# A change to a kernel

A Trainium2 kernel in Tile for eight cores. Each change is traced through the code before it is run; then its result is given, and at the end why.

## The kernel

This version passes the check below.

~~~python
import math
import concourse.bass as bass
from concourse import mybir
BF = mybir.dt.bfloat16
F32 = mybir.dt.float32
U16 = mybir.dt.uint16
U32 = mybir.dt.uint32
ACT = mybir.ActivationFunctionType
OP = mybir.AluOpType
AX = mybir.AxisListType
LAMBDA_INIT = 0.8 - 0.6 * math.exp(-0.3 * (2 - 1))
EPS = 1e-5
ALL8 = ("core_a", "core_b", "hbm")
C_GELU = math.sqrt(2.0 / math.pi)
TMIN = 2.0 ** -6
def input_shard_spec():
    return {
        "L0_attn_x": (None, ALL8, None),
        "L0_ffn_w_gating": (None, None, ALL8),
        "L0_ffn_w_linear": (ALL8, None),
    }
def kernel(tc, ins, outs):
    nc = tc.nc
    x = ins["L0_attn_x"]
    wqkv = ins["L0_attn_Wqkv"]
    wproj = ins["L0_attn_Wproj"]
    wg = ins["L0_ffn_w_gating"]
    wl = ins["L0_ffn_w_linear"]
    out = outs[0]
    with (
        tc.sbuf_pool(name="cst", bufs=1) as cp,
        tc.sbuf_pool(name="wrk", bufs=3) as wp,
        tc.psum_pool(name="ps", bufs=2) as pp,
    ):
        pid = nc.gpsimd.partition_id()
        x_sb = cp.tile([128, 256], BF, name="x_sb")
        nc.sync.dma_start(out=x_sb[:], in_=x[0])
        wcat = cp.tile([128, 768], BF, name="wcat")
        nc.sync.dma_start(
            out=wcat[:, 0:512].rearrange("p (g t f) -> p g t f", g=2, t=2),
            in_=wg.rearrange("g (t p) f -> p g t f", p=128),
        )
        nc.sync.dma_start(out=wcat[:, 512:768], in_=wl[:, :])
        wqkv_sb = cp.tile([128, 2, 768], BF, name="wqkv_sb")
        nc.scalar.dma_start(out=wqkv_sb[:], in_=wqkv.rearrange("(t p) f -> p t f", p=128))
        lam_sb = cp.tile([128, 4, 8], BF, name="lam_sb")
        for i, nm in enumerate(["L0_attn_lambda_q1", "L0_attn_lambda_q2", "L0_attn_lambda_k1", "L0_attn_lambda_k2"]):
            nc.gpsimd.dma_start(out=lam_sb[:, i, :], in_=ins[nm][:].partition_broadcast(128))
        wproj_sb = cp.tile([128, 2, 256], BF, name="wproj_sb")
        nc.scalar.dma_start(out=wproj_sb[:], in_=wproj.rearrange("(t p) f -> p t f", p=128))
        ident = cp.tile([128, 128], BF, name="ident")
        nc.gpsimd.memset(ident[:], 0.0)
        nc.gpsimd.affine_select(out=ident[:], in_=ident[:], compare_op=OP.not_equal, fill=1.0,
                                base=0, pattern=[[-1, 128]], channel_multiplier=1)
        nhalf = cp.tile([128, 16], F32, name="nhalf")
        nc.gpsimd.memset(nhalf[:], -0.5)
        v_sb = cp.tile([128, 8, 2, 17], BF, name="v_sb")
        nc.vector.memset(v_sb[:], 1.0)
        wq_pad = cp.tile([128, 2, 4, 32], BF, name="wq_pad")
        wk_pad = cp.tile([128, 2, 4, 32], BF, name="wk_pad")
        nc.vector.memset(wq_pad[:], 0.0)
        nc.vector.memset(wk_pad[:], 0.0)
        wv = cp.tile([128, 2, 32], BF, name="wv")
        every_x = cp.tile([128, 8, 256], BF, name="every_x")
        wall = cp.tile([128, 8, 768], BF, name="wall")
        groups = [[0, 1, 2, 3], [4, 5, 6], [7]]
        dall = [cp.tile([128, len(g), 8, 32], BF, name=f"dall{i}") for i, g in enumerate(groups)]
        every_y = cp.tile([128, 8, 256], BF, name="every_y")
        def quant(dst, src, n, tag, eng=nc.vector):
            e = wp.tile([128, n], U16, name=tag + "e", bufs=1)
            eng.tensor_scalar(out=e[:], in0=src.bitcast(U16), scalar1=0x7F80, scalar2=None, op0=OP.bitwise_and)
            m = wp.tile([128, n], BF, name=tag + "m", bufs=1)
            eng.tensor_scalar(out=m[:], in0=e[:].bitcast(BF), scalar1=TMIN, scalar2=24.0, op0=OP.max, op1=OP.mult)
            s = wp.tile([128, n], BF, name=tag + "s", bufs=1)
            eng.tensor_tensor(out=s[:], in0=src, in1=m[:], op=OP.add)
            eng.tensor_tensor(out=dst, in0=s[:], in1=m[:], op=OP.subtract)
        with tc.collective(
            replica_groups=[list(range(8))],
            shared_outs=[every_x[:], wall[:], every_y[:]] + [d[:] for d in dall],
            sems=3 + len(groups),
        ) as cc:
            sems = cc.sems
            st = cp.tile([128, 6], F32, name="st")
            nc.vector.bn_stats(out=st[:], in_=x_sb[:])
            mv = cp.tile([128, 2], F32, name="mv")
            nc.vector.bn_aggr(out=mv[:], in_=st[:])
            ve = cp.tile([128, 1], F32, name="ve")
            nc.vector.tensor_scalar(out=ve[:], in0=mv[:, 1:2], scalar1=EPS, scalar2=None, op0=OP.add)
            rstd = cp.tile([128, 1], F32, name="rstd")
            nc.gpsimd.tensor_tensor(out=rstd[:], in0=ve[:], in1=nhalf[:, 0:1], op=OP.pow)
            xn = cp.tile([128, 256], F32, name="xn")
            nc.vector.tensor_scalar(out=xn[:], in0=x_sb[:], scalar1=mv[:, 0:1], scalar2=rstd[:],
                                    op0=OP.subtract, op1=OP.mult)
            xnb = cp.tile([128, 256], BF, name="xnb")
            nc.vector.tensor_copy(out=xnb[:], in_=xn[:])
            pt = pp.tile([128, 2, 128], BF, name="pt", tag="mi")
            for t in range(2):
                nc.tensor.transpose(out=pt[:, t, :], in_=xnb[:, t * 128:(t + 1) * 128], identity=ident[:])
            xnT = cp.tile([128, 256], BF, name="xnT")
            nc.vector.tensor_copy(out=xnT[:], in_=pt[:].rearrange("p a b -> p (a b)"))
            cc.remote_dma_broadcast_einops(every_x[:], xnT[:], remote_sem=sems[0], repeat="R p f -> S p R f")
            wq8 = cp.tile([128, 768], BF, name="wq8")
            quant(wq8[:], wcat[:], 768, "wq")
            cc.remote_dma_broadcast_einops(wall[:], wq8[:], remote_sem=sems[1], repeat="R p f -> S p R f")
            for dst, base in ((wq_pad, 0), (wk_pad, 128)):
                for t in range(2):
                    nc.gpsimd.tensor_copy(
                        out=dst[:, :, 2 * t:2 * t + 2, 0:8],
                        in_=wqkv_sb[:, :, bass.ds(pid * 16 + (base + 256 * t), 16)].rearrange("p k (h d) -> p k h d", h=2),
                    )
            nc.gpsimd.tensor_copy(out=wv[:], in_=wqkv_sb[:, :, bass.ds(pid * 32 + 512, 32)])
            xe = cp.tile([128, 256], U32, name="xe")
            nc.vector.tensor_scalar(out=xe[:], in0=xn[:].bitcast(U32), scalar1=0x7F800000, scalar2=None, op0=OP.bitwise_and)
            xm = cp.tile([128, 256], F32, name="xm")
            nc.vector.tensor_scalar(out=xm[:], in0=xe[:].bitcast(F32), scalar1=TMIN, scalar2=24.0, op0=OP.max, op1=OP.mult)
            xs = cp.tile([128, 256], BF, name="xs")
            nc.vector.tensor_tensor(out=xs[:], in0=xn[:], in1=xm[:], op=OP.add)
            xq = cp.tile([128, 256], BF, name="xq")
            nc.vector.tensor_tensor(out=xq[:], in0=xs[:], in1=xm[:], op=OP.subtract)
            pt2 = pp.tile([128, 2, 128], BF, name="pt2", tag="mi")
            for t in range(2):
                nc.tensor.transpose(out=pt2[:, t, :], in_=xq[:, t * 128:(t + 1) * 128], identity=ident[:])
            xqT = cp.tile([128, 2, 128], BF, name="xqT")
            nc.vector.tensor_copy(out=xqT[:], in_=pt2[:])
            lp = cp.tile([128, 2, 8], F32, name="lp")
            nc.vector.tensor_tensor(out=lp[:], in0=lam_sb[:, 0:2, :], in1=lam_sb[:, 2:4, :], op=OP.mult)
            ls = cp.tile([128, 2], F32, name="ls")
            nc.vector.reduce_sum(out=ls[:], in_=lp[:], axis=AX.X)
            le = cp.tile([128, 2], F32, name="le")
            nc.scalar.activation(out=le[:], in_=ls[:], func=ACT.Exp)
            nlam = cp.tile([128, 1], F32, name="nlam")
            nc.vector.tensor_tensor(out=nlam[:], in0=le[:, 1:2], in1=le[:, 0:1], op=OP.subtract)
            nc.vector.tensor_scalar(out=nlam[:], in0=nlam[:], scalar1=-LAMBDA_INIT, scalar2=None, op0=OP.add)
            cc.wait_inc(sems[0], 16, acquire=[every_x[:]])
            qT = cp.tile([128, 1024], BF, name="qT")
            kT = cp.tile([128, 1024], BF, name="kT")
            ex = every_x[:].rearrange("p r (t f) -> p r t f", t=2)
            for (r0, r1) in ((0, 2), (2, 4), (4, 8)):
                n = (r1 - r0) * 128
                ps = pp.tile([128, 2, 512], F32, name="ps", tag="S")
                for qk, w in enumerate((wq_pad, wk_pad)):
                    for t in range(2):
                        nc.tensor.matmul(ps[:, qk, 0:n], lhsT=w[:, t].rearrange("p a b -> p (a b)"),
                                         rhs=ex[:, r0:r1, t, :], start=(t == 0), stop=(t == 1))
                nc.scalar.copy(out=qT[:, r0 * 128:r1 * 128], in_=ps[:, 0, 0:n])
                nc.vector.tensor_copy(out=kT[:, r0 * 128:r1 * 128], in_=ps[:, 1, 0:n])
                pv = pp.tile([128, 4, 32], F32, name="pv", tag="mi")
                for r in range(r0, r1):
                    for t in range(2):
                        nc.tensor.matmul(pv[:, r - r0, :], lhsT=ex[:, r, t, :], rhs=wv[:, t, :],
                                         start=(t == 0), stop=(t == 1))
                nc.vector.tensor_copy(out=v_sb[:, r0:r1, :, 0:16],
                                      in_=pv[:, 0:r1 - r0, :].rearrange("p r (h d) -> p r h d", h=2))
            blocks = [(i, j) for i in range(8) for j in [i] + list(range(i))]
            acc = {}
            first = {}
            def emit_group(gi):
                g = groups[gi]
                n = len(g)
                a = acc[gi]
                rec = wp.tile([128, n * 4], F32, name="rec", tag="rec", bufs=2)
                nc.vector.reciprocal(out=rec[:], in_=a[:, 0:n * 4, 16])
                A = wp.tile([128, n * 4, 16], F32, name="A", tag="A", bufs=2)
                nc.vector.tensor_tensor(out=A[:], in0=a[:, 0:n * 4, 0:16],
                                        in1=rec[:].unsqueeze(2).to_broadcast([128, n * 4, 16]), op=OP.mult)
                Av = A[:].rearrange("p (n t h) d -> p n t (h d)", n=n, t=2)
                df = wp.tile([128, n * 2, 16], F32, name="df", tag="df", bufs=2)
                nc.vector.scalar_tensor_tensor(out=df[:].rearrange("p (n h) d -> p n (h d)", n=n), in0=Av[:, :, 1, :],
                                               scalar=nlam[:], in1=Av[:, :, 0, :], op0=OP.mult, op1=OP.add)
                sq = wp.tile([128, n * 2, 16], F32, name="sq", tag="sq", bufs=2)
                nc.vector.tensor_tensor(out=sq[:], in0=df[:], in1=df[:], op=OP.mult)
                ss = wp.tile([128, n * 2], F32, name="ss", tag="ss", bufs=2)
                nc.vector.reduce_sum(out=ss[:], in_=sq[:], axis=AX.X)
                k = 1.0 / (1.0 - LAMBDA_INIT) ** 2
                nc.vector.tensor_scalar(out=ss[:], in0=ss[:], scalar1=k / 16.0, scalar2=k * EPS, op0=OP.mult, op1=OP.add)
                rr = wp.tile([128, n * 2], F32, name="rr", tag="rr", bufs=2)
                nc.gpsimd.tensor_tensor(out=rr[:], in0=ss[:], in1=nhalf[:, 0:n * 2], op=OP.pow)
                dn = wp.tile([128, n * 32], BF, name="dn", tag=f"dn{gi}", bufs=1)
                nc.vector.tensor_tensor(out=dn[:].rearrange("p (m d) -> p m d", d=16), in0=df[:],
                                        in1=rr[:].unsqueeze(2).to_broadcast([128, n * 2, 16]), op=OP.mult)
                cc.remote_dma_broadcast_einops(dall[gi][:], dn[:].rearrange("p (n f) -> p n f", n=n), remote_sem=sems[3 + gi],
                                               repeat="R p n f -> S p n R f")
            def attn_units(lo, hi):
                for u in range(lo, hi):
                    blk = blocks[u * 4:(u + 1) * 4]
                    for p in range(2):
                        su = pp.tile([128, 2, 4, 128], F32, name="su", tag="S")
                        for bi, (i, j) in enumerate(blk):
                            for h in range(2):
                                r = 32 * (2 * p + h)
                                nc.tensor.matmul(su[:, h, bi, :], lhsT=kT[r:r + 8, j * 128:(j + 1) * 128],
                                                 rhs=qT[r:r + 8, i * 128:(i + 1) * 128], start=True, stop=True)
                        pr = wp.tile([128, 2, 4, 128], BF, name="pr", tag="pr", bufs=4)
                        nc.scalar.activation(out=pr[:], in_=su[:], func=ACT.Exp, scale=1.0 / math.sqrt(8.0))
                        for bi, (i, j) in enumerate(blk):
                            if i == j:
                                nc.gpsimd.affine_select(out=pr[:, :, bi, :], in_=pr[:, :, bi, :], compare_op=OP.is_ge,
                                                        fill=0.0, base=0, pattern=[[0, 2], [1, 128]], channel_multiplier=-1)
                        for bi, (i, j) in enumerate(blk):
                            gi = [k for k, g in enumerate(groups) if i in g][0]
                            if gi not in acc:
                                acc[gi] = pp.tile([128, 28, 17], F32, name="acc", tag="acc")
                            for h in range(2):
                                m = (i - groups[gi][0]) * 4 + 2 * p + h
                                nc.tensor.matmul(acc[gi][:, m, :], lhsT=pr[:, h, bi, :], rhs=v_sb[:, j, h, :],
                                                 start=(gi not in first), stop=(j == max(i - 1, 0)),
                                                 skip_group_check=True)
                                first[gi] = True
                    for gi, g in enumerate(groups):
                        if blk and any(b == (g[-1], max(g[-1] - 1, 0)) for b in blk):
                            emit_group(gi)
            attn_units(0, 5)
            cc.wait_inc(sems[1], 16, acquire=[wall[:]])
            gu = cp.tile([128, 2, 8, 128], BF, name="gu")
            for c in range(4):
                pg = pp.tile([128, 2, 2, 128], F32, name="pg", tag="mi")
                for hh in range(2):
                    for g in range(2):
                        for t in range(2):
                            nc.tensor.matmul(pg[:, g, hh, :],
                                             lhsT=wall[:, 2 * c + hh, (g * 2 + t) * 128:(g * 2 + t + 1) * 128],
                                             rhs=xqT[:, t, :], start=(t == 0), stop=(t == 1))
                nc.vector.tensor_copy(out=gu[:, :, 2 * c:2 * c + 2, :], in_=pg[:])
            gg = gu[:, 0].rearrange("p a b -> p (a b)")
            uu = gu[:, 1].rearrange("p a b -> p (a b)")
            act = cp.tile([128, 1024], BF, name="act")
            actq = cp.tile([128, 1024], BF, name="actq")
            s1 = cp.tile([128, 1024], F32, name="s1")
            nc.gpsimd.tensor_tensor(out=s1[:], in0=gg, in1=gg, op=OP.mult)
            nc.vector.tensor_scalar(out=s1[:], in0=s1[:], scalar1=0.044715, scalar2=1.0, op0=OP.mult, op1=OP.add)
            s2 = cp.tile([128, 1024], F32, name="s2")
            nc.vector.tensor_tensor(out=s2[:], in0=s1[:], in1=gg, op=OP.mult)
            th = cp.tile([128, 1024], F32, name="th")
            nc.scalar.activation(out=th[:], in_=s2[:], func=ACT.Tanh, scale=C_GELU)
            ge = cp.tile([128, 1024], BF, name="ge")
            nc.vector.scalar_tensor_tensor(out=ge[:], in0=th[:], scalar=1.0, in1=gg, op0=OP.add, op1=OP.mult)
            nc.vector.scalar_tensor_tensor(out=act[:], in0=ge[:], scalar=0.5, in1=uu, op0=OP.mult, op1=OP.mult)
            quant(actq[:], act[:], 1024, "aq")
            po = pp.tile([128, 256], F32, name="po", tag="mi")
            for k in range(8):
                nc.tensor.matmul(po[:], lhsT=actq[:, k * 128:(k + 1) * 128], rhs=wall[:, k, 512:768],
                                 start=(k == 0), stop=(k == 7))
            ff = cp.tile([128, 256], BF, name="ff")
            nc.vector.tensor_copy(out=ff[:], in_=po[:])
            yy = cp.tile([128, 256], BF, name="yy")
            nc.vector.tensor_tensor(out=yy[:], in0=ff[:], in1=x_sb[:], op=OP.add)
            cc.remote_dma_broadcast_einops(every_y[:], yy[:], remote_sem=sems[2], repeat="R p f -> S p R f")
            attn_units(5, 9)
            cc.wait_inc(sems[2], 16, acquire=[every_y[:]])
            for gi, g in enumerate(groups):
                cc.wait_inc(sems[3 + gi], 16, acquire=[dall[gi][:]])
                for ii, i in enumerate(g):
                    pd = pp.tile([128, 2, 128], BF, name="pd", tag="mi")
                    for t in range(2):
                        nc.tensor.transpose(out=pd[:, t, :], in_=dall[gi][:, ii, 4 * t:4 * t + 4, :].rearrange("p a b -> p (a b)"),
                                            identity=ident[:])
                    dT = wp.tile([128, 2, 128], BF, name="dT", tag="dT", bufs=2)
                    nc.vector.tensor_copy(out=dT[:], in_=pd[:])
                    pf = pp.tile([128, 256], F32, name="pf", tag="mi")
                    for t in range(2):
                        nc.tensor.matmul(pf[:], lhsT=dT[:, t, :], rhs=wproj_sb[:, t, :], start=(t == 0), stop=(t == 1))
                    fo = wp.tile([128, 256], BF, name="fo", tag="fo", bufs=3)
                    nc.vector.tensor_tensor(out=fo[:], in0=pf[:], in1=every_y[:, i, :], op=OP.add)
                    nc.sync.dma_start(out=out[0, i * 128:(i + 1) * 128, :], in_=fo[:])
~~~

## The check

Each version is built for the chip and then run in the instruction-level simulator with its race detector on. The run must end, and the outputs must be finite and agree with the reference within bounds. A version can fail by a data race, a semaphore race, a deadlock, NaN or inf, wrong values, a read of memory that it has not written, or a refusal by the build. The simulator fills memory that was never written with NaN and refuses most reads of bytes that still belong to an earlier tile. Tile gives a tile its slot at its first write; tiles of one tag take their slots in the order in which the code first writes them, while other ready work may be reordered; a deadlock over slots is found when the kernel is built.

## Change 1, to the kernel above

~~~diff
--- before.py
+++ after.py
@@ -45,7 +45,7 @@
         nc.scalar.dma_start(out=wqkv_sb[:], in_=wqkv.rearrange("(t p) f -> p t f", p=128))
         lam_sb = cp.tile([128, 4, 8], BF, name="lam_sb")
         for i, nm in enumerate(["L0_attn_lambda_q1", "L0_attn_lambda_q2", "L0_attn_lambda_k1", "L0_attn_lambda_k2"]):
-            nc.gpsimd.dma_start(out=lam_sb[:, i, :], in_=ins[nm][:].partition_broadcast(128))
+            nc.sync.dma_start(out=lam_sb[:, i, :], in_=ins[nm][:].partition_broadcast(128))
         wproj_sb = cp.tile([128, 2, 256], BF, name="wproj_sb")
         nc.scalar.dma_start(out=wproj_sb[:], in_=wproj.rearrange("(t p) f -> p t f", p=128))
         ident = cp.tile([128, 128], BF, name="ident")
@@ -64,44 +64,41 @@
         every_x = cp.tile([128, 8, 256], BF, name="every_x")
         wall = cp.tile([128, 8, 768], BF, name="wall")
         groups = [[0, 1, 2, 3], [4, 5, 6], [7]]
+        steps = [1, 2, 3, 4, 4, 4, 4, 3, 3, 4, 4]
         dall = [cp.tile([128, len(g), 8, 32], BF, name=f"dall{i}") for i, g in enumerate(groups)]
         every_y = cp.tile([128, 8, 256], BF, name="every_y")
-        def quant(dst, src, n, tag, eng=nc.vector):
-            e = wp.tile([128, n], U16, name=tag + "e", bufs=1)
-            eng.tensor_scalar(out=e[:], in0=src.bitcast(U16), scalar1=0x7F80, scalar2=None, op0=OP.bitwise_and)
-            m = wp.tile([128, n], BF, name=tag + "m", bufs=1)
-            eng.tensor_scalar(out=m[:], in0=e[:].bitcast(BF), scalar1=TMIN, scalar2=24.0, op0=OP.max, op1=OP.mult)
-            s = wp.tile([128, n], BF, name=tag + "s", bufs=1)
-            eng.tensor_tensor(out=s[:], in0=src, in1=m[:], op=OP.add)
-            eng.tensor_tensor(out=dst, in0=s[:], in1=m[:], op=OP.subtract)
-        with tc.collective(
-            replica_groups=[list(range(8))],
-            shared_outs=[every_x[:], wall[:], every_y[:]] + [d[:] for d in dall],
-            sems=3 + len(groups),
-        ) as cc:
+        SC = 1.0 / math.sqrt(8.0)
+        KR = 1.0 / (1.0 - LAMBDA_INIT) ** 2
+        with (
+            tc.collective(
+                replica_groups=[list(range(8))],
+                shared_outs=[every_x[:], wall[:], every_y[:]] + [d[:] for d in dall],
+                sems=3 + len(groups),
+            ) as cc,
+            tc.manual_schedule(),
+        ):
             sems = cc.sems
+            V = nc.vector
             st = cp.tile([128, 6], F32, name="st")
-            nc.vector.bn_stats(out=st[:], in_=x_sb[:])
+            V.bn_stats(out=st[:], in_=x_sb[:])
             mv = cp.tile([128, 2], F32, name="mv")
-            nc.vector.bn_aggr(out=mv[:], in_=st[:])
+            V.bn_aggr(out=mv[:], in_=st[:])
             ve = cp.tile([128, 1], F32, name="ve")
-            nc.vector.tensor_scalar(out=ve[:], in0=mv[:, 1:2], scalar1=EPS, scalar2=None, op0=OP.add)
+            V.tensor_scalar(out=ve[:], in0=mv[:, 1:2], scalar1=EPS, scalar2=None, op0=OP.add)
             rstd = cp.tile([128, 1], F32, name="rstd")
             nc.gpsimd.tensor_tensor(out=rstd[:], in0=ve[:], in1=nhalf[:, 0:1], op=OP.pow)
-            xn = cp.tile([128, 256], F32, name="xn")
-            nc.vector.tensor_scalar(out=xn[:], in0=x_sb[:], scalar1=mv[:, 0:1], scalar2=rstd[:],
-                                    op0=OP.subtract, op1=OP.mult)
             xnb = cp.tile([128, 256], BF, name="xnb")
-            nc.vector.tensor_copy(out=xnb[:], in_=xn[:])
-            pt = pp.tile([128, 2, 128], BF, name="pt", tag="mi")
+            V.tensor_scalar(out=xnb[:], in0=x_sb[:], scalar1=mv[:, 0:1], scalar2=rstd[:],
+                            op0=OP.subtract, op1=OP.mult)
+            pt = pp.tile([128, 2, 128], BF, name="pt", tag="A", bufs=1)
             for t in range(2):
                 nc.tensor.transpose(out=pt[:, t, :], in_=xnb[:, t * 128:(t + 1) * 128], identity=ident[:])
+            xn = cp.tile([128, 256], F32, name="xn")
+            V.tensor_scalar(out=xn[:], in0=x_sb[:], scalar1=mv[:, 0:1], scalar2=rstd[:],
+                            op0=OP.subtract, op1=OP.mult)
             xnT = cp.tile([128, 256], BF, name="xnT")
-            nc.vector.tensor_copy(out=xnT[:], in_=pt[:].rearrange("p a b -> p (a b)"))
+            V.tensor_copy(out=xnT[:], in_=pt[:].rearrange("p a b -> p (a b)"))
             cc.remote_dma_broadcast_einops(every_x[:], xnT[:], remote_sem=sems[0], repeat="R p f -> S p R f")
-            wq8 = cp.tile([128, 768], BF, name="wq8")
-            quant(wq8[:], wcat[:], 768, "wq")
-            cc.remote_dma_broadcast_einops(wall[:], wq8[:], remote_sem=sems[1], repeat="R p f -> S p R f")
             for dst, base in ((wq_pad, 0), (wk_pad, 128)):
                 for t in range(2):
                     nc.gpsimd.tensor_copy(
@@ -109,156 +106,249 @@
                         in_=wqkv_sb[:, :, bass.ds(pid * 16 + (base + 256 * t), 16)].rearrange("p k (h d) -> p k h d", h=2),
                     )
             nc.gpsimd.tensor_copy(out=wv[:], in_=wqkv_sb[:, :, bass.ds(pid * 32 + 512, 32)])
+            wqe = cp.tile([128, 768], U16, name="wqe")
+            wqm = cp.tile([128, 768], BF, name="wqm")
+            wqs = cp.tile([128, 768], BF, name="wqs")
+            wq8 = cp.tile([128, 768], BF, name="wq8")
             xe = cp.tile([128, 256], U32, name="xe")
-            nc.vector.tensor_scalar(out=xe[:], in0=xn[:].bitcast(U32), scalar1=0x7F800000, scalar2=None, op0=OP.bitwise_and)
             xm = cp.tile([128, 256], F32, name="xm")
-            nc.vector.tensor_scalar(out=xm[:], in0=xe[:].bitcast(F32), scalar1=TMIN, scalar2=24.0, op0=OP.max, op1=OP.mult)
             xs = cp.tile([128, 256], BF, name="xs")
-            nc.vector.tensor_tensor(out=xs[:], in0=xn[:], in1=xm[:], op=OP.add)
             xq = cp.tile([128, 256], BF, name="xq")
-            nc.vector.tensor_tensor(out=xq[:], in0=xs[:], in1=xm[:], op=OP.subtract)
-            pt2 = pp.tile([128, 2, 128], BF, name="pt2", tag="mi")
+            lp = cp.tile([128, 2, 8], F32, name="lp")
+            ls = cp.tile([128, 2], F32, name="ls")
+            le = cp.tile([128, 2], F32, name="le")
+            nlam = cp.tile([128, 1], F32, name="nlam")
+            V.tensor_scalar(out=wqe[:], in0=wcat[:].bitcast(U16), scalar1=0x7F80, scalar2=None, op0=OP.bitwise_and)
+            V.tensor_scalar(out=xe[:], in0=xn[:].bitcast(U32), scalar1=0x7F800000, scalar2=None, op0=OP.bitwise_and)
+            V.tensor_scalar(out=wqm[:], in0=wqe[:].bitcast(BF), scalar1=TMIN, scalar2=24.0, op0=OP.max, op1=OP.mult)
+            V.tensor_scalar(out=xm[:], in0=xe[:].bitcast(F32), scalar1=TMIN, scalar2=24.0, op0=OP.max, op1=OP.mult)
+            V.tensor_tensor(out=wqs[:], in0=wcat[:], in1=wqm[:], op=OP.add)
+            V.tensor_tensor(out=xs[:], in0=xn[:], in1=xm[:], op=OP.add)
+            V.tensor_tensor(out=wq8[:], in0=wqs[:], in1=wqm[:], op=OP.subtract)
+            cc.remote_dma_broadcast_einops(wall[:], wq8[:], remote_sem=sems[1], repeat="R p f -> S p R f")
+            V.tensor_tensor(out=xq[:], in0=xs[:], in1=xm[:], op=OP.subtract)
+            V.tensor_tensor(out=lp[:], in0=lam_sb[:, 0:2, :], in1=lam_sb[:, 2:4, :], op=OP.mult)
+            pt2 = pp.tile([128, 2, 128], BF, name="pt2", tag="A", bufs=1)
             for t in range(2):
                 nc.tensor.transpose(out=pt2[:, t, :], in_=xq[:, t * 128:(t + 1) * 128], identity=ident[:])
+            V.reduce_sum(out=ls[:], in_=lp[:], axis=AX.X)
+            nc.scalar.activation(out=le[:], in_=ls[:], func=ACT.Exp)
             xqT = cp.tile([128, 2, 128], BF, name="xqT")
-            nc.vector.tensor_copy(out=xqT[:], in_=pt2[:])
-            lp = cp.tile([128, 2, 8], F32, name="lp")
-            nc.vector.tensor_tensor(out=lp[:], in0=lam_sb[:, 0:2, :], in1=lam_sb[:, 2:4, :], op=OP.mult)
-            ls = cp.tile([128, 2], F32, name="ls")
-            nc.vector.reduce_sum(out=ls[:], in_=lp[:], axis=AX.X)
-            le = cp.tile([128, 2], F32, name="le")
-            nc.scalar.activation(out=le[:], in_=ls[:], func=ACT.Exp)
-            nlam = cp.tile([128, 1], F32, name="nlam")
-            nc.vector.tensor_tensor(out=nlam[:], in0=le[:, 1:2], in1=le[:, 0:1], op=OP.subtract)
-            nc.vector.tensor_scalar(out=nlam[:], in0=nlam[:], scalar1=-LAMBDA_INIT, scalar2=None, op0=OP.add)
+            V.tensor_copy(out=xqT[:], in_=pt2[:])
+            V.tensor_tensor(out=nlam[:], in0=le[:, 1:2], in1=le[:, 0:1], op=OP.subtract)
+            V.tensor_scalar(out=nlam[:], in0=nlam[:], scalar1=-LAMBDA_INIT, scalar2=None, op0=OP.add)
             cc.wait_inc(sems[0], 16, acquire=[every_x[:]])
             qT = cp.tile([128, 1024], BF, name="qT")
             kT = cp.tile([128, 1024], BF, name="kT")
             ex = every_x[:].rearrange("p r (t f) -> p r t f", t=2)
-            for (r0, r1) in ((0, 2), (2, 4), (4, 8)):
+            def qk_proj(r0, r1, on_act):
                 n = (r1 - r0) * 128
-                ps = pp.tile([128, 2, 512], F32, name="ps", tag="S")
+                ps = pp.tile([128, 2, 256], F32, name="ps", tag="B", bufs=1)
                 for qk, w in enumerate((wq_pad, wk_pad)):
                     for t in range(2):
                         nc.tensor.matmul(ps[:, qk, 0:n], lhsT=w[:, t].rearrange("p a b -> p (a b)"),
                                          rhs=ex[:, r0:r1, t, :], start=(t == 0), stop=(t == 1))
-                nc.scalar.copy(out=qT[:, r0 * 128:r1 * 128], in_=ps[:, 0, 0:n])
-                nc.vector.tensor_copy(out=kT[:, r0 * 128:r1 * 128], in_=ps[:, 1, 0:n])
-                pv = pp.tile([128, 4, 32], F32, name="pv", tag="mi")
-                for r in range(r0, r1):
+                if on_act:
+                    nc.scalar.copy(out=qT[:, r0 * 128:r1 * 128], in_=ps[:, 0, 0:n])
+                else:
+                    V.tensor_copy(out=qT[:, r0 * 128:r1 * 128], in_=ps[:, 0, 0:n])
+                V.tensor_copy(out=kT[:, r0 * 128:r1 * 128], in_=ps[:, 1, 0:n])
+            def v_proj():
+                pv = pp.tile([128, 8, 32], F32, name="pv", tag="A", bufs=1)
+                for r in range(8):
                     for t in range(2):
-                        nc.tensor.matmul(pv[:, r - r0, :], lhsT=ex[:, r, t, :], rhs=wv[:, t, :],
+                        nc.tensor.matmul(pv[:, r, :], lhsT=ex[:, r, t, :], rhs=wv[:, t, :],
                                          start=(t == 0), stop=(t == 1))
-                nc.vector.tensor_copy(out=v_sb[:, r0:r1, :, 0:16],
-                                      in_=pv[:, 0:r1 - r0, :].rearrange("p r (h d) -> p r h d", h=2))
+                V.tensor_copy(out=v_sb[:, :, :, 0:16], in_=pv[:].rearrange("p r (h d) -> p r h d", h=2))
             blocks = [(i, j) for i in range(8) for j in [i] + list(range(i))]
+            cuts = [0]
+            for n in steps:
+                cuts.append(cuts[-1] + n)
+            assert cuts[-1] == len(blocks)
             acc = {}
             first = {}
-            def emit_group(gi):
+            prs = {}
+            gof = {i: gi for gi, g in enumerate(groups) for i in g}
+            def scores(k):
+                blk = blocks[cuts[k]:cuts[k + 1]]
+                sus = [pp.tile([128, 2, 4, 128], F32, name="su", tag="S", bufs=3) for _ in range(2)]
+                for bi, (i, j) in enumerate(blk):
+                    for p in range(2):
+                        for h in range(2):
+                            r = 32 * (2 * p + h)
+                            nc.tensor.matmul(sus[p][:, h, bi, :], lhsT=kT[r:r + 8, j * 128:(j + 1) * 128],
+                                             rhs=qT[r:r + 8, i * 128:(i + 1) * 128], start=True, stop=True)
+                prs[k] = []
+                for p in range(2):
+                    nb = len(blk)
+                    pr = wp.tile([128, 2, 4, 128], BF, name="pr", tag="pr", bufs=6)
+                    nc.scalar.activation(out=pr[:, :, 0:nb, :], in_=sus[p][:, :, 0:nb, :], func=ACT.Exp, scale=SC)
+                    for bi, (i, j) in enumerate(blk):
+                        if i == j:
+                            nc.gpsimd.affine_select(out=pr[:, :, bi, :], in_=pr[:, :, bi, :], compare_op=OP.is_ge,
+                                                    fill=0.0, base=0, pattern=[[0, 2], [1, 128]], channel_multiplier=-1)
+                    prs[k].append(pr)
+            def values(k, p):
+                blk = blocks[cuts[k]:cuts[k + 1]]
+                for bi, (i, j) in enumerate(blk):
+                    gi = gof[i]
+                    if gi not in acc:
+                        acc[gi] = pp.tile([128, 28, 17], F32, name="acc", tag="A", bufs=1)
+                    for h in range(2):
+                        m = (i - groups[gi][0]) * 4 + 2 * p + h
+                        nc.tensor.matmul(acc[gi][:, m, :], lhsT=prs[k][p][:, h, bi, :], rhs=v_sb[:, j, h, :],
+                                         start=(gi not in first), stop=(j == max(i - 1, 0)), skip_group_check=True)
+                        first[gi] = True
+            def normalise(gi):
                 g = groups[gi]
                 n = len(g)
                 a = acc[gi]
                 rec = wp.tile([128, n * 4], F32, name="rec", tag="rec", bufs=2)
-                nc.vector.reciprocal(out=rec[:], in_=a[:, 0:n * 4, 16])
+                V.reciprocal(out=rec[:], in_=a[:, 0:n * 4, 16])
                 A = wp.tile([128, n * 4, 16], F32, name="A", tag="A", bufs=2)
-                nc.vector.tensor_tensor(out=A[:], in0=a[:, 0:n * 4, 0:16],
-                                        in1=rec[:].unsqueeze(2).to_broadcast([128, n * 4, 16]), op=OP.mult)
+                V.tensor_tensor(out=A[:], in0=a[:, 0:n * 4, 0:16],
+                                in1=rec[:].unsqueeze(2).to_broadcast([128, n * 4, 16]), op=OP.mult)
                 Av = A[:].rearrange("p (n t h) d -> p n t (h d)", n=n, t=2)
                 df = wp.tile([128, n * 2, 16], F32, name="df", tag="df", bufs=2)
-                nc.vector.scalar_tensor_tensor(out=df[:].rearrange("p (n h) d -> p n (h d)", n=n), in0=Av[:, :, 1, :],
-                                               scalar=nlam[:], in1=Av[:, :, 0, :], op0=OP.mult, op1=OP.add)
+                V.scalar_tensor_tensor(out=df[:].rearrange("p (n h) d -> p n (h d)", n=n), in0=Av[:, :, 1, :],
+                                       scalar=nlam[:], in1=Av[:, :, 0, :], op0=OP.mult, op1=OP.add)
                 sq = wp.tile([128, n * 2, 16], F32, name="sq", tag="sq", bufs=2)
-                nc.vector.tensor_tensor(out=sq[:], in0=df[:], in1=df[:], op=OP.mult)
+                V.tensor_tensor(out=sq[:], in0=df[:], in1=df[:], op=OP.mult)
                 ss = wp.tile([128, n * 2], F32, name="ss", tag="ss", bufs=2)
-                nc.vector.reduce_sum(out=ss[:], in_=sq[:], axis=AX.X)
-                k = 1.0 / (1.0 - LAMBDA_INIT) ** 2
-                nc.vector.tensor_scalar(out=ss[:], in0=ss[:], scalar1=k / 16.0, scalar2=k * EPS, op0=OP.mult, op1=OP.add)
+                V.reduce_sum(out=ss[:], in_=sq[:], axis=AX.X)
+                V.tensor_scalar(out=ss[:], in0=ss[:], scalar1=KR / 16.0, scalar2=KR * EPS, op0=OP.mult, op1=OP.add)
                 rr = wp.tile([128, n * 2], F32, name="rr", tag="rr", bufs=2)
                 nc.gpsimd.tensor_tensor(out=rr[:], in0=ss[:], in1=nhalf[:, 0:n * 2], op=OP.pow)
+                return df, rr
+            def send(gi, df, rr):
+                n = len(groups[gi])
                 dn = wp.tile([128, n * 32], BF, name="dn", tag=f"dn{gi}", bufs=1)
-                nc.vector.tensor_tensor(out=dn[:].rearrange("p (m d) -> p m d", d=16), in0=df[:],
-                                        in1=rr[:].unsqueeze(2).to_broadcast([128, n * 2, 16]), op=OP.mult)
+                V.tensor_tensor(out=dn[:].rearrange("p (m d) -> p m d", d=16), in0=df[:],
+                                in1=rr[:].unsqueeze(2).to_broadcast([128, n * 2, 16]), op=OP.mult)
                 cc.remote_dma_broadcast_einops(dall[gi][:], dn[:].rearrange("p (n f) -> p n f", n=n), remote_sem=sems[3 + gi],
                                                repeat="R p n f -> S p n R f")
-            def attn_units(lo, hi):
-                for u in range(lo, hi):
-                    blk = blocks[u * 4:(u + 1) * 4]
-                    for p in range(2):
-                        su = pp.tile([128, 2, 4, 128], F32, name="su", tag="S")
-                        for bi, (i, j) in enumerate(blk):
-                            for h in range(2):
-                                r = 32 * (2 * p + h)
-                                nc.tensor.matmul(su[:, h, bi, :], lhsT=kT[r:r + 8, j * 128:(j + 1) * 128],
-                                                 rhs=qT[r:r + 8, i * 128:(i + 1) * 128], start=True, stop=True)
-                        pr = wp.tile([128, 2, 4, 128], BF, name="pr", tag="pr", bufs=4)
-                        nc.scalar.activation(out=pr[:], in_=su[:], func=ACT.Exp, scale=1.0 / math.sqrt(8.0))
-                        for bi, (i, j) in enumerate(blk):
-                            if i == j:
-                                nc.gpsimd.affine_select(out=pr[:, :, bi, :], in_=pr[:, :, bi, :], compare_op=OP.is_ge,
-                                                        fill=0.0, base=0, pattern=[[0, 2], [1, 128]], channel_multiplier=-1)
-                        for bi, (i, j) in enumerate(blk):
-                            gi = [k for k, g in enumerate(groups) if i in g][0]
-                            if gi not in acc:
-                                acc[gi] = pp.tile([128, 28, 17], F32, name="acc", tag="acc")
-                            for h in range(2):
-                                m = (i - groups[gi][0]) * 4 + 2 * p + h
-                                nc.tensor.matmul(acc[gi][:, m, :], lhsT=pr[:, h, bi, :], rhs=v_sb[:, j, h, :],
-                                                 start=(gi not in first), stop=(j == max(i - 1, 0)),
-                                                 skip_group_check=True)
-                                first[gi] = True
-                    for gi, g in enumerate(groups):
-                        if blk and any(b == (g[-1], max(g[-1] - 1, 0)) for b in blk):
-                            emit_group(gi)
-            attn_units(0, 5)
-            cc.wait_inc(sems[1], 16, acquire=[wall[:]])
             gu = cp.tile([128, 2, 8, 128], BF, name="gu")
-            for c in range(4):
-                pg = pp.tile([128, 2, 2, 128], F32, name="pg", tag="mi")
+            act = cp.tile([128, 1024], BF, name="act")
+            actq = cp.tile([128, 1024], BF, name="actq")
+            s1 = cp.tile([128, 1024], F32, name="s1")
+            s2 = cp.tile([128, 1024], F32, name="s2")
+            th = cp.tile([128, 1024], F32, name="th")
+            ge = cp.tile([128, 1024], BF, name="ge")
+            ae = cp.tile([128, 1024], U16, name="ae")
+            am = cp.tile([128, 1024], BF, name="am")
+            asm = cp.tile([128, 1024], BF, name="asm")
+            def ffn_up(c):
+                pg = pp.tile([128, 2, 2, 128], F32, name="pg", tag="B", bufs=1)
                 for hh in range(2):
                     for g in range(2):
                         for t in range(2):
                             nc.tensor.matmul(pg[:, g, hh, :],
                                              lhsT=wall[:, 2 * c + hh, (g * 2 + t) * 128:(g * 2 + t + 1) * 128],
                                              rhs=xqT[:, t, :], start=(t == 0), stop=(t == 1))
-                nc.vector.tensor_copy(out=gu[:, :, 2 * c:2 * c + 2, :], in_=pg[:])
-            gg = gu[:, 0].rearrange("p a b -> p (a b)")
-            uu = gu[:, 1].rearrange("p a b -> p (a b)")
-            act = cp.tile([128, 1024], BF, name="act")
-            actq = cp.tile([128, 1024], BF, name="actq")
-            s1 = cp.tile([128, 1024], F32, name="s1")
-            nc.gpsimd.tensor_tensor(out=s1[:], in0=gg, in1=gg, op=OP.mult)
-            nc.vector.tensor_scalar(out=s1[:], in0=s1[:], scalar1=0.044715, scalar2=1.0, op0=OP.mult, op1=OP.add)
-            s2 = cp.tile([128, 1024], F32, name="s2")
-            nc.vector.tensor_tensor(out=s2[:], in0=s1[:], in1=gg, op=OP.mult)
-            th = cp.tile([128, 1024], F32, name="th")
-            nc.scalar.activation(out=th[:], in_=s2[:], func=ACT.Tanh, scale=C_GELU)
-            ge = cp.tile([128, 1024], BF, name="ge")
-            nc.vector.scalar_tensor_tensor(out=ge[:], in0=th[:], scalar=1.0, in1=gg, op0=OP.add, op1=OP.mult)
-            nc.vector.scalar_tensor_tensor(out=act[:], in0=ge[:], scalar=0.5, in1=uu, op0=OP.mult, op1=OP.mult)
-            quant(actq[:], act[:], 1024, "aq")
-            po = pp.tile([128, 256], F32, name="po", tag="mi")
-            for k in range(8):
-                nc.tensor.matmul(po[:], lhsT=actq[:, k * 128:(k + 1) * 128], rhs=wall[:, k, 512:768],
-                                 start=(k == 0), stop=(k == 7))
-            ff = cp.tile([128, 256], BF, name="ff")
-            nc.vector.tensor_copy(out=ff[:], in_=po[:])
-            yy = cp.tile([128, 256], BF, name="yy")
-            nc.vector.tensor_tensor(out=yy[:], in0=ff[:], in1=x_sb[:], op=OP.add)
-            cc.remote_dma_broadcast_einops(every_y[:], yy[:], remote_sem=sems[2], repeat="R p f -> S p R f")
-            attn_units(5, 9)
+                V.tensor_copy(out=gu[:, :, 2 * c:2 * c + 2, :], in_=pg[:])
+            def ffn_gelu_a(f):
+                sl = slice(f * 512, (f + 1) * 512)
+                gg = gu[:, 0].rearrange("p a b -> p (a b)")[:, sl]
+                V.tensor_tensor(out=s1[:, sl], in0=gg, in1=gg, op=OP.mult)
+                V.tensor_scalar(out=s1[:, sl], in0=s1[:, sl], scalar1=0.044715, scalar2=1.0, op0=OP.mult, op1=OP.add)
+                V.tensor_tensor(out=s2[:, sl], in0=s1[:, sl], in1=gg, op=OP.mult)
+                nc.scalar.activation(out=th[:, sl], in_=s2[:, sl], func=ACT.Tanh, scale=C_GELU)
+            def ffn_gelu_b(f):
+                sl = slice(f * 512, (f + 1) * 512)
+                gg = gu[:, 0].rearrange("p a b -> p (a b)")[:, sl]
+                uu = gu[:, 1].rearrange("p a b -> p (a b)")[:, sl]
+                V.scalar_tensor_tensor(out=ge[:, sl], in0=th[:, sl], scalar=1.0, in1=gg, op0=OP.add, op1=OP.mult)
+                V.scalar_tensor_tensor(out=act[:, sl], in0=ge[:, sl], scalar=0.5, in1=uu, op0=OP.mult, op1=OP.mult)
+                V.tensor_scalar(out=ae[:, sl], in0=act[:, sl].bitcast(U16), scalar1=0x7F80, scalar2=None, op0=OP.bitwise_and)
+                V.tensor_scalar(out=am[:, sl], in0=ae[:, sl].bitcast(BF), scalar1=TMIN, scalar2=24.0, op0=OP.max, op1=OP.mult)
+                V.tensor_tensor(out=asm[:, sl], in0=act[:, sl], in1=am[:, sl], op=OP.add)
+                V.tensor_tensor(out=actq[:, sl], in0=asm[:, sl], in1=am[:, sl], op=OP.subtract)
+            def ffn_down():
+                po = pp.tile([128, 256], F32, name="po", tag="B", bufs=1)
+                for k in range(8):
+                    nc.tensor.matmul(po[:], lhsT=actq[:, k * 128:(k + 1) * 128], rhs=wall[:, k, 512:768],
+                                     start=(k == 0), stop=(k == 7))
+                ff = cp.tile([128, 256], BF, name="ff")
+                V.tensor_copy(out=ff[:], in_=po[:])
+                yy = cp.tile([128, 256], BF, name="yy")
+                V.tensor_tensor(out=yy[:], in0=ff[:], in1=x_sb[:], op=OP.add)
+                cc.remote_dma_broadcast_einops(every_y[:], yy[:], remote_sem=sems[2], repeat="R p f -> S p R f")
+            def project(gi, ii, tag):
+                i = groups[gi][ii]
+                bufs = 3 if tag == "S" else 1
+                pd = pp.tile([128, 2, 128], BF, name="pd", tag=tag, bufs=bufs)
+                for t in range(2):
+                    nc.tensor.transpose(out=pd[:, t, :], in_=dall[gi][:, ii, 4 * t:4 * t + 4, :].rearrange("p a b -> p (a b)"),
+                                        identity=ident[:])
+                dT = wp.tile([128, 2, 128], BF, name="dT", tag="dT", bufs=2)
+                V.tensor_copy(out=dT[:], in_=pd[:])
+                pf = pp.tile([128, 256], F32, name="pf", tag=tag, bufs=bufs)
+                for t in range(2):
+                    nc.tensor.matmul(pf[:], lhsT=dT[:, t, :], rhs=wproj_sb[:, t, :], start=(t == 0), stop=(t == 1))
+                fo = wp.tile([128, 256], BF, name="fo", tag="fo", bufs=3)
+                V.tensor_tensor(out=fo[:], in0=pf[:], in1=every_y[:, i, :], op=OP.add)
+                nc.sync.dma_start(out=out[0, i * 128:(i + 1) * 128, :], in_=fo[:])
+            qk_proj(0, 1, True)
+            scores(0)
+            qk_proj(1, 2, True)
+            scores(1)
+            v_proj()
+            qk_proj(2, 4, False)
+            scores(2)
+            values(0, 0)
+            values(0, 1)
+            qk_proj(4, 6, False)
+            values(1, 0)
+            scores(3)
+            values(1, 1)
+            qk_proj(6, 8, False)
+            values(2, 0)
+            cc.wait_inc(sems[1], 16, acquire=[wall[:]])
+            scores(4)
+            values(2, 1)
+            values(3, 0)
+            ffn_up(0)
+            scores(5)
+            values(3, 1)
+            d0 = normalise(0)
+            values(4, 0)
+            ffn_up(1)
+            scores(6)
+            send(0, *d0)
+            values(4, 1)
+            values(5, 0)
+            ffn_gelu_a(0)
+            ffn_up(2)
+            scores(7)
+            ffn_gelu_b(0)
+            values(5, 1)
+            values(6, 0)
+            ffn_up(3)
+            scores(8)
+            ffn_gelu_a(1)
+            values(6, 1)
+            values(7, 0)
+            scores(9)
+            ffn_gelu_b(1)
+            values(7, 1)
+            values(8, 0)
+            values(8, 1)
+            d1 = normalise(1)
+            ffn_down()
+            scores(10)
+            values(9, 0)
+            values(9, 1)
+            send(1, *d1)
+            values(10, 0)
+            values(10, 1)
             cc.wait_inc(sems[2], 16, acquire=[every_y[:]])
-            for gi, g in enumerate(groups):
-                cc.wait_inc(sems[3 + gi], 16, acquire=[dall[gi][:]])
-                for ii, i in enumerate(g):
-                    pd = pp.tile([128, 2, 128], BF, name="pd", tag="mi")
-                    for t in range(2):
-                        nc.tensor.transpose(out=pd[:, t, :], in_=dall[gi][:, ii, 4 * t:4 * t + 4, :].rearrange("p a b -> p (a b)"),
-                                            identity=ident[:])
-                    dT = wp.tile([128, 2, 128], BF, name="dT", tag="dT", bufs=2)
-                    nc.vector.tensor_copy(out=dT[:], in_=pd[:])
-                    pf = pp.tile([128, 256], F32, name="pf", tag="mi")
-                    for t in range(2):
-                        nc.tensor.matmul(pf[:], lhsT=dT[:, t, :], rhs=wproj_sb[:, t, :], start=(t == 0), stop=(t == 1))
-                    fo = wp.tile([128, 256], BF, name="fo", tag="fo", bufs=3)
-                    nc.vector.tensor_tensor(out=fo[:], in0=pf[:], in1=every_y[:, i, :], op=OP.add)
-                    nc.sync.dma_start(out=out[0, i * 128:(i + 1) * 128, :], in_=fo[:])
+            cc.wait_inc(sems[3], 16, acquire=[dall[0][:]])
+            d2 = normalise(2)
+            for ii in range(4):
+                project(0, ii, "S")
+            send(2, *d2)
+            cc.wait_inc(sems[4], 16, acquire=[dall[1][:]])
+            for ii in range(3):
+                project(1, ii, "S")
+            cc.wait_inc(sems[5], 16, acquire=[dall[2][:]])
+            project(2, 0, "S")
~~~

### Trace

1. The hunks, in order.
 - The `lam_sb` loads go from `nc.gpsimd` to `nc.sync`.
 - `steps` is added, `quant` is removed, and the body runs under `tc.manual_schedule()` inside the collective.
 - The normalisation writes `xnb` directly, with `xn` after it. `pt` and `pt2` move to PSUM tag "A", `bufs=1`.
 - The quantisations are written out in `cp` tiles (`wqe`, `wqm`, `wqs`, `xe`, and others).
 - The q/k projection becomes `qk_proj` on tag "B", `bufs=1`, with q and k in one `[128, 2, 256]` tile. The v projection is one `pv` on "A".
 - Attention is split into `scores` ("S", `bufs=3`; `pr`, `bufs=6`) and `values` (`acc` on "A", `bufs=1`).
 - `emit_group` is split into `normalise` and `send`. The FFN is split into `ffn_up`, `ffn_gelu_a`, `ffn_gelu_b` and `ffn_down`.
 - `project` puts `pd` and `pf` on "S". A hand-ordered call list closes the body.

2. Lambda loads. Is `nc.sync` legal here? The Trainium skill lets a plain copy be issued from SP and restricts casts to GpSimd. The destination is BF. The dtype of the lambda inputs is not printed. `x`, `wg` and `wl` already go to BF tiles on `nc.sync`, and `wqkv` and `wproj` to BF tiles on `nc.scalar`, so those inputs are bf16. A lambda of another dtype would be refused, but no printed line suggests one. The source repeats over partitions, and a repeated source is allowed. This stays a small open risk.

3. PSUM space. "A": the largest tile is `acc`, 28*17*4 = 1904 bytes, one bank. "B": `ps` is 2*256*4 = 2048 and `pg` 2*2*128*4 = 2048, one bank. "S": `su` is 2*4*128*4 = 4096, two banks, times 3 gives six. The sum is 1 + 1 + 6 = 8 banks, exactly the memory. Every tile in `pp` names its own `bufs`, so the pool default of 2 adds nothing. `project` gives 3 for "S", matching. It fits.

4. Block cuts. `steps` sums to 1+2+3+4+4+4+4+3+3+4+4 = 36, the number of pairs 1+2+3+4+5+6+7+8. Cuts are 0,1,3,6,10,14,18,22,25,28,32,36. Group 0 (i=0..3) holds 10 blocks, group 1 (i=4..6) 18, group 2 (i=7) 8. Boundaries 10 and 28 are both cuts, so units 0-3, 4-8 and 9-10 each stay inside one group. The assert holds.

5. Tag "A" with one slot. The first writes run `pt`, `pt2`, `pv`, `acc0`, `acc1`, `acc2`. Does any first write precede the last read of its predecessor in the code?
 - `pt` is last read by the `xnT` copy, before the `pt2` transposes.
 - `pt2` is last read by the `xqT` copy, before `v_proj()`.
 - `pv` is read by the `v_sb` copy, before `values(0, 0)`.
 - `acc0` is last read by the `A` multiply in `normalise(0)`, and the next call is `values(4, 0)`, which first writes `acc1`.
 - `acc1` is read in `normalise(1)`, after `values(8, 1)`; `acc2` starts at `values(9, 0)`.

 All releases come earlier, so no slot cycle arises.

6. Tag "S" and `pr`. `scores(k)` uses `su` 2k and 2k+1, needing the slots of `su` 2k-3 and 2k-2. Their readers are the Exp activations of units k-2 and k-1, already issued. `pr` 2k+p reuses the buffer of unit k-3, so it is enough that `values(k-3, p)` precedes `scores(k)`. `scores(3)`: `values(0, *)` is before. `scores(4)`: `values(1, 1)` is before. `scores(5)`: `values(2, 1)` follows `scores(4)` and is before. `scores(6)`: `values(3, 1)` is before. `scores(7)`: `values(4, 1)`. `scores(8)`: `values(5, 1)` sits between the two. `scores(9)`: `values(6, 1)`. `scores(10)`: `values(7, 1)`. No activation waits on a later matmul.

7. Score matmuls now interleave p. Do different row tiles meet in one bank? Row 32*(2p+h) gives 0 and 32 in `su0` banks 0 and 1, and 64 and 96 in `su1` banks 0 and 1. Each row tile has its own bank within a unit. Slot reuse passes through the Exp read, so two units cannot overlap in a bank. No collision.

8. `qk_proj` puts q and k in one bank. Does the k group's `start` harm q? The q pair t=0, t=1 is complete before k's `start` clears bits, and clearing touches bits, not data. With `on_act`, ScalarE reads `ps[:, 0]` and VectorE reads `ps[:, 1]` of one bank, which the Trainium skill counts as a collision even for two reads. The two accesses are within one tile, and Tile orders any two engines on one bank within a tensor. The hand schedule sets issue order; nothing printed says it drops the generated semaphores. This closes on that tracking.

9. Accumulation bits in `acc`. `start=(gi not in first)` fires once per group, on the first issued matmul, clearing the bank on all four quadrants. Later columns find clear bits and overwrite, then add. Order p=0 then p=1 per unit keeps one `start`. Columns: group 0 has m up to 15, group 1 up to 11, group 2 up to 3, and `normalise` reads `0:n*4`. All are written.

10. Written before read. `scores(0)` needs q/k block 0, from `qk_proj(0, 1)`. `scores(1)` needs block 1, given by `qk_proj(1, 2)`. `scores(2)` and `scores(3)` use blocks up to 3, given by `qk_proj(2, 4)`. `scores(4)` comes after both remaining projections. A short unit writes `su` for `0:nb`, and Exp, `affine_select` and `values` use only that range. `v_sb` column 16 keeps the memset of 1.0.

11. FFN. `ffn_gelu_a(0)` reads flat columns 0:512, ranks 0-3, from `ffn_up(0)` and `ffn_up(1)`, both earlier. `ffn_gelu_a(1)` follows `ffn_up(3)`. `ffn_gelu_b(f)` follows its `th`. `ffn_down()` follows both halves. On "B", each `pg` and `po` follows the copy of its predecessor. `wall` is acquired before `ffn_up(0)`. The squaring moves to VectorE with SBUF operands, which is legal.

12. Normalisation and sends. `xnb` is the same fp32 result rounded to BF as before. `xn` is written before `xe` reads it. `df` and `rr` have 2 buffers over three groups; the third use, `normalise(2)`, comes after `send(0, *d0)`, the last reader of the first.

13. Waits. Each send (0: x, 1: wall, 3: group 0, 2: y, 4: group 1, 5: group 2) precedes its wait. `send(2)` follows the wait on `sems[3]`, but every core has issued `send(0)` long before, so no core-to-core cycle forms. `project` reads `every_y` after `sems[2]` and each `dall` after its own wait. Each semaphore still has one stream and one wait of 16.

14. Weighing. No fault follows from the printed lines. The riskiest access is the one-bank `ps` read by two engines, closed by Tile's same-bank ordering; next is the single "A" slot, closed by `normalise(0)` before `values(4, 0)` and `normalise(1)` before `values(9, 0)`. Left over are the lambda dtype and the unseen details of `manual_schedule`. The forecast is a pass.

Verdict before the run: it passes the check (chance of passing: 84 in 100).

### Result

The version passed the check.

## Why change 1 passed

A near version deadlocked:

~~~text
concourse.bass_interp.DeadlockException: Deadlock detected!
Tile acc_663 (needed by I-664, InstMatmult from kernel.py::199) is waiting for a slot of tag 'A' of pool 'ps' (bufs=1); all of that tag's slots are held by acc_449.
If the tiles on a line above must be live at the same time, raise bufs= for their tag or give some of them another tag.
Core 0, ins I-665, InstMatmult from kernel.py::199 deadlocked waiting for instruction I-664, InstMatmult from kernel.py::199 to start in instruction I-665
Core 0, ins I-666, InstMatmult from kernel.py::199 deadlocked waiting for instruction I-664, InstMatmult from kernel.py::199 to start in instruction I-666
[cut]
~~~

From that version to this one:

~~~diff
--- before.py
+++ after.py
@@ -65,5 +65,5 @@
         wall = cp.tile([128, 8, 768], BF, name="wall")
         groups = [[0, 1, 2, 3], [4, 5, 6], [7]]
-        steps = [1, 2, 3, 4, 4, 4, 4, 4, 4, 4, 2]
+        steps = [1, 2, 3, 4, 4, 4, 4, 3, 3, 4, 4]
         dall = [cp.tile([128, len(g), 8, 32], BF, name=f"dall{i}") for i, g in enumerate(groups)]
         every_y = cp.tile([128, 8, 256], BF, name="every_y")
@@ -333,8 +333,8 @@
             values(7, 1)
             values(8, 0)
+            values(8, 1)
+            d1 = normalise(1)
             ffn_down()
             scores(10)
-            values(8, 1)
-            d1 = normalise(1)
             values(9, 0)
             values(9, 1)
~~~

The easiest place to break is PSUM tag "A": `acc` has one slot (`bufs=1`), so `acc[2]` can get it only after the last read of `acc[1]`, the `A` multiply in `normalise(1)`. What keeps this right is `steps = [1, 2, 3, 4, 4, 4, 4, 3, 3, 4, 4]`. Its cuts are 0, 1, 3, 6, 10, 14, 18, 22, 25, 28, 32, 36. Both group ends, 10 and 28, are cuts, so `values(8, 0)` and `values(8, 1)` touch only `acc[1]`, and `acc[2]` is first written in `values(9, 0)`, after `normalise(1)`.

The near version's list cuts at 26 and 30, so its unit 8 holds blocks 26 and 27 of group 1 and 28 and 29 of group 2. There `values(8, 0)` must first write `acc[2]` while `values(8, 1)` has yet to add to `acc[1]` and `normalise(1)` to read it; both come later. The message says `acc_663` waits for a slot of tag 'A' held by `acc_449`; these can only be `acc[2]` and `acc[1]`, since both lists cut at 10 and `normalise(0)` precedes `values(4, 0)`. The later matmuls queue behind `I-664`. The deciding rule, slot release after the last access, comes from the code and the message.

Moving `normalise(1)` earlier would not cure the old cuts, since `values(8, 0)` still precedes it (not run). The original kernel gave "acc" two slots.

On a chip. No chip run of this version is shown, and a pass in the simulator leaves that open.

The trace in hindsight. The forecast was right. Step 4, with both group ends on cuts, and step 5, with `acc1` read in `normalise(1)` before `values(9, 0)`, decided it; the near version lost the cut at 28, so its `acc2` began in `values(8, 0)`, before `normalise(1)`. The eight banks, the 36 blocks, the column limits 15, 11 and 3, and the `pr` reuse order all recount correctly. Step 2 rested on a guess about the lambda dtype, and step 8 on Tile's same-bank ordering holding under `manual_schedule`, which is not printed; the result settles both for the check only. Step 14 ranked the `ps` bank above the "A" slot, which the near version shows to be the closer danger.

To carry over. When work in a hand-ordered schedule is cut into units and an accumulator tag has one slot, check that no unit spans two accumulators: the last read of the old one must not depend on work queued behind the first write of the new one.
